# Reordering of the start-up phase: decay tables, first-block normalisation and FFN, and the zeroing of the attention buffers are spread through the weight quantisation

A Trainium2 kernel in raw Bass, reviewed for correctness before it was run.

## The reference

~~~python
import numpy as np
import jax
import jax.numpy as jnp
def _softmax(x, axis=-1):
    return jax.nn.softmax(x, axis=axis)
def _gelu(x):
    return jax.nn.gelu(x, approximate=True)
def _silu(x):
    return jax.nn.silu(x)
def _sigmoid(x):
    return jax.nn.sigmoid(x)
def _layernorm(x, axis=-1, eps=1e-05):
    m = jnp.mean(x, axis=axis, keepdims=True)
    v = jnp.var(x, axis=axis, keepdims=True)
    return (x - m) / jnp.sqrt(v + eps)
def _scatter_add(tgt, idx, src, axis=0):
    return tgt.at[idx].add(src)
def _segment_sum(src, seg, n):
    return jax.ops.segment_sum(src, seg, n)
kernel_name = 'mk_recurrent_d1_jaxref_r2_12dc44'
def setup_inputs(seed: int=0):
    np.random.seed(seed)
    _w = jnp.asarray
    def _L0_attn_setup():
        import jax, jax.numpy as jnp
        import numpy as np
        DIM = 1024
        HEADS = 16
        HEAD_DIM = DIM // HEADS
        CHUNK = 128
        B, N = (4, 1024)
        def _rmsnorm(x, w, eps):
            return x * jax.lax.rsqrt(jnp.mean(x * x, axis=-1, keepdims=True) + eps) * w
        def _weight_quant(w):
            scale = 1.0 / jnp.clip(jnp.mean(jnp.abs(w)), 1e-05, None)
            q = jnp.clip(jnp.round(w * scale), -1.0, 1.0) / scale
            return w + jax.lax.stop_gradient(q - w)
        def _forward(x, qkv_w, qkv_norm_w, proj_w, proj_norm_w, norm_w, s):
            Bb, Nn, C = x.shape
            H, D, T = (HEADS, HEAD_DIM, CHUNK)
            nc = Nn // T
            eps = jnp.finfo(x.dtype).eps
            scale = D ** (-0.5)
            h = _rmsnorm(x, qkv_norm_w, eps)
            qkv = h @ _weight_quant(qkv_w).T
            qkv = qkv.reshape(Bb, Nn, 3, H, D)
            q, k, v = (qkv[:, :, 0], qkv[:, :, 1], qkv[:, :, 2])
            def chunks(t):
                return t.reshape(Bb, nc, T, H, D).transpose(1, 0, 3, 2, 4)
            qc, kc, vc = (chunks(q), chunks(k), chunks(v))
            tt = jnp.arange(T, dtype=x.dtype)
            lam_t = jnp.exp(-s[:, None] * tt)
            lam_rev = jnp.exp(-s[:, None] * (T - tt))
            diff = tt[:, None] - tt[None, :]
            mask = jnp.where(diff >= 0, jnp.exp(-s[:, None, None] * diff), 0.0)
            lam_T = jnp.exp(-s * T)[:, None, None]
            def step(S, qkv_c):
                qi, ki, vi = qkv_c
                scores = jnp.einsum('bhtd,bhsd,hts->bhts', qi, ki, mask)
                intra = jnp.einsum('bhts,bhsd->bhtd', scores, vi)
                cross = jnp.einsum('bhtd,ht,bhde->bhte', qi, lam_t, S)
                o = scale * (intra + cross)
                kv = jnp.einsum('bhtd,ht,bhte->bhde', ki, lam_rev, vi)
                return (lam_T * S + kv, o)
            S0 = jnp.zeros((Bb, H, D, D), x.dtype)
            _, outs = jax.lax.scan(step, S0, (qc, kc, vc))
            out = outs.transpose(1, 0, 3, 2, 4).reshape(Bb, Nn, C)
            out = _rmsnorm(out, norm_w, 1e-06)
            out = _rmsnorm(out, proj_norm_w, eps) @ _weight_quant(proj_w).T
            return out
        key = jax.random.key(seed)
        ks = jax.random.split(key, 3)
        x = jax.random.normal(ks[0], (B, N, DIM), jnp.float32)
        bound = float(1.0 / np.sqrt(DIM))
        qkv_w = jax.random.uniform(ks[1], (3 * DIM, DIM), jnp.float32, -bound, bound)
        proj_w = jax.random.uniform(ks[2], (DIM, DIM), jnp.float32, -bound, bound)
        return {'x': x, 'qkv_w': qkv_w, 'qkv_norm_w': jnp.ones((DIM,), jnp.float32), 'proj_w': proj_w, 'proj_norm_w': jnp.ones((DIM,), jnp.float32), 'norm_w': jnp.ones((DIM,), jnp.float32), 's': jnp.full((HEADS,), 0.02, jnp.float32)}
    _L0_attn_in = _L0_attn_setup()
    def _L0_ffn_setup():
        import jax, jax.numpy as jnp
        import numpy as np
        B, S, D_IN, D_OUT = (4, 1024, 1024, 1024)
        EPS = 1e-10
        key = jax.random.key(seed)
        kx, kw, kb = jax.random.split(key, 3)
        x = jax.random.normal(kx, (B, S, D_IN), dtype=jnp.float32)
        weight = jax.random.normal(kw, (D_OUT, D_IN), dtype=jnp.float32) * 0.02
        bias = jax.random.normal(kb, (D_OUT,), dtype=jnp.float32) * 0.02
        return {'x': x, 'weight': weight, 'bias': bias}
    _L0_ffn_in = _L0_ffn_setup()
    _d = {'L0_attn_x': _L0_attn_in['x'], 'L0_attn_qkv_w': _L0_attn_in['qkv_w'], 'L0_attn_qkv_norm_w': _L0_attn_in['qkv_norm_w'], 'L0_attn_proj_w': _L0_attn_in['proj_w'], 'L0_attn_proj_norm_w': _L0_attn_in['proj_norm_w'], 'L0_attn_norm_w': _L0_attn_in['norm_w'], 'L0_attn_s': _L0_attn_in['s'], 'L0_ffn_weight': _L0_ffn_in['weight'], 'L0_ffn_bias': _L0_ffn_in['bias']}
    _x0 = _d['L0_attn_x']
    _d['L0_attn_x'] = jax.random.normal(jax.random.fold_in(jax.random.key(seed), 1), (4, 1024, 1024), dtype=_x0.dtype)
    del _x0
    return _d
def reference(L0_attn_x, L0_attn_qkv_w, L0_attn_qkv_norm_w, L0_attn_proj_w, L0_attn_proj_norm_w, L0_attn_norm_w, L0_attn_s, L0_ffn_weight, L0_ffn_bias):
    def _L0_attn_ref(x, qkv_w, qkv_norm_w, proj_w, proj_norm_w, norm_w, s):
        import jax, jax.numpy as jnp
        import numpy as np
        DIM = 1024
        HEADS = 16
        HEAD_DIM = DIM // HEADS
        CHUNK = 128
        B, N = (4, 1024)
        def _rmsnorm(x, w, eps):
            return x * jax.lax.rsqrt(jnp.mean(x * x, axis=-1, keepdims=True) + eps) * w
        def _weight_quant(w):
            scale = 1.0 / jnp.clip(jnp.mean(jnp.abs(w)), 1e-05, None)
            q = jnp.clip(jnp.round(w * scale), -1.0, 1.0) / scale
            return w + jax.lax.stop_gradient(q - w)
        def _forward(x, qkv_w, qkv_norm_w, proj_w, proj_norm_w, norm_w, s):
            Bb, Nn, C = x.shape
            H, D, T = (HEADS, HEAD_DIM, CHUNK)
            nc = Nn // T
            eps = jnp.finfo(x.dtype).eps
            scale = D ** (-0.5)
            h = _rmsnorm(x, qkv_norm_w, eps)
            qkv = h @ _weight_quant(qkv_w).T
            qkv = qkv.reshape(Bb, Nn, 3, H, D)
            q, k, v = (qkv[:, :, 0], qkv[:, :, 1], qkv[:, :, 2])
            def chunks(t):
                return t.reshape(Bb, nc, T, H, D).transpose(1, 0, 3, 2, 4)
            qc, kc, vc = (chunks(q), chunks(k), chunks(v))
            tt = jnp.arange(T, dtype=x.dtype)
            lam_t = jnp.exp(-s[:, None] * tt)
            lam_rev = jnp.exp(-s[:, None] * (T - tt))
            diff = tt[:, None] - tt[None, :]
            mask = jnp.where(diff >= 0, jnp.exp(-s[:, None, None] * diff), 0.0)
            lam_T = jnp.exp(-s * T)[:, None, None]
            def step(S, qkv_c):
                qi, ki, vi = qkv_c
                scores = jnp.einsum('bhtd,bhsd,hts->bhts', qi, ki, mask)
                intra = jnp.einsum('bhts,bhsd->bhtd', scores, vi)
                cross = jnp.einsum('bhtd,ht,bhde->bhte', qi, lam_t, S)
                o = scale * (intra + cross)
                kv = jnp.einsum('bhtd,ht,bhte->bhde', ki, lam_rev, vi)
                return (lam_T * S + kv, o)
            S0 = jnp.zeros((Bb, H, D, D), x.dtype)
            _, outs = jax.lax.scan(step, S0, (qc, kc, vc))
            out = outs.transpose(1, 0, 3, 2, 4).reshape(Bb, Nn, C)
            out = _rmsnorm(out, norm_w, 1e-06)
            out = _rmsnorm(out, proj_norm_w, eps) @ _weight_quant(proj_w).T
            return out
        return _forward(x, qkv_w, qkv_norm_w, proj_w, proj_norm_w, norm_w, s)
    def _L0_ffn_ref(x, weight, bias):
        import jax, jax.numpy as jnp
        import numpy as np
        B, S, D_IN, D_OUT = (4, 1024, 1024, 1024)
        EPS = 1e-10
        scale = jnp.mean(jnp.abs(weight))
        w_t = jnp.clip(jnp.round(weight / (scale + EPS)), -1.0, 1.0)
        w_ste = weight + jax.lax.stop_gradient(w_t * scale - weight)
        return jnp.einsum('bsi,oi->bso', x, w_ste) + bias
    x = L0_attn_x
    xn = _layernorm(x, axis=-1)
    s = _L0_attn_ref(xn, L0_attn_qkv_w, L0_attn_qkv_norm_w, L0_attn_proj_w, L0_attn_proj_norm_w, L0_attn_norm_w, L0_attn_s)
    g = _silu(_L0_ffn_ref(xn, L0_ffn_weight, L0_ffn_bias))
    x = x + s * g
    return x
_drawn_inputs = setup_inputs
def setup_inputs(seed=0):
    import zlib
    import numpy as np
    out = dict(_drawn_inputs(seed))
    spreads = {'L0_attn_qkv_norm_w': (1.0, 0.2),
     'L0_attn_proj_norm_w': (1.0, 0.6),
     'L0_attn_norm_w': (1.0, 0.6),
     'L0_attn_s': (0.019999999552965164, 0.6)}
    factors = {'L0_ffn_bias': 8.0}
    for name, (base, spread) in spreads.items():
        noise = np.random.default_rng([zlib.crc32(name.encode()), seed]).standard_normal(out[name].shape)
        drawn = base * np.exp(spread * noise) if base else spread * noise
        out[name] = jnp.asarray(drawn.astype(out[name].dtype))
    for name, factor in factors.items():
        out[name] = (out[name] * factor).astype(out[name].dtype)
    return out
~~~

## The kernel before

This version passed the check below.

Parts that the change does not touch are left out, as marked.

~~~python
from contextlib import ExitStack
import concourse.bass as bass
from concourse import mybir
ALU = mybir.AluOpType
ACT = mybir.ActivationFunctionType
AX_X = mybir.AxisListType.X
F32 = mybir.dt.float32
F32R = mybir.dt.float32r
F16 = mybir.dt.float16
F8 = mybir.dt.float8e4
P = 128
BANK = 512
T = 128
CHUNKS = 2
BT = CHUNKS * T
LN_EPS = 1e-5
NORM_EPS = 1e-6
F32_EPS = 2.0 ** -23
QKV_CLIP = 1e-5
FFN_EPS = 1e-10
MAGIC = 1.5 * 2.0 ** 23
Y_SCALE = 2.0 ** 10
class Stage:
    def __init__(self, nc, ctx, name, step=1):
        self.sem, self.step, self.count = ctx.enter_context(nc.semaphore(name)), step, 0
    def mark(self, instruction):
        instruction.then_inc(self.sem, self.step)
        self.count += self.step
        return self, self.count
# ... lines 30 to 40 left out
def program(nc, x, qkv_w, qkv_norm_w, proj_w, proj_norm_w, norm_w, decay, ffn_w, ffn_b, out):
    batch, seq, C = x.shape
    H = decay.shape[0]
    D = C // H
    NCB = C // P
    HALF = C // BANK
    CPH = NCB // HALF
    NB = batch * seq // BT
    NCHUNK = seq // T
    assert 2 * D == P and T == P and C == HALF * BANK and seq % BT == 0
    PR = NCB
    x_rows = x.rearrange("b n c -> (b n) c")
    out_rows = out.rearrange("b n c -> (b n) c")
    with ExitStack() as ctx:
        def sb(name, shape, dt=F32):
            return ctx.enter_context(nc.sbuf_tensor(name, shape, dt))
        def ps(name, shape):
            return ctx.enter_context(nc.psum_tensor(name, shape, F32))
        def stage(name, step=1):
            return Stage(nc, ctx, name, step)
        wait_for = Waits()
        def pe_wait(*m): wait_for("pe", nc.tensor, *m)
        def dve_wait(*m): wait_for("dve", nc.vector, *m)
        def act_wait(*m): wait_for("act", nc.scalar, *m)
        def pool_wait(*m): wait_for("pool", nc.gpsimd, *m)
        def sync_wait(*m): wait_for("sync", nc.sync, *m)
        pe, dve, act, pool, sync = nc.tensor, nc.vector, nc.scalar, nc.gpsimd, nc.sync
        last_on_pool = [None]
        def on_pool(stage, issue):
            pool_wait(last_on_pool[0])
            last_on_pool[0] = stage.mark(issue())
            return last_on_pool[0]
        qkv_q = sb("qkv_q", [P, NCB, 3 * C], F8)
        ffn_q = sb("ffn_q", [P, NCB, C], F8)
# ... lines 75 to 80 left out
        b_lo = sb("b_lo", [P, NCB, BT], F16)
        b_full = sb("b_full", [P, 2, CPH, P])
        gate = sb("gate", [P, CHUNKS, C])
        Q_OFF, K_OFF = 0, PR * BT * 2
        V_OFF = K_OFF + PR * BT
        O_OFF = V_OFF + CHUNKS * C
        QL_OFF = O_OFF
        ST_OFF = QL_OFF + 2 * C
        SM_OFF = ST_OFF + 2 * PR * P
        NSC = C // (2 * T)
        SQ_OFF = SM_OFF + NSC * 2 * T
        RAW = (SQ_OFF + 2 * BANK) // C
        arena = sb("arena", [P, RAW * C])
        o_hi = sb("o_hi", [P, CHUNKS, PR, T], F32R)
        o_lo = sb("o_lo", [P, CHUNKS, PR, T], F32R)
        q_diag = arena[:, Q_OFF:K_OFF].rearrange("p (r c t) -> p r c t", r=PR, c=CHUNKS)
        k_t = arena[:, K_OFF:V_OFF].rearrange("p (r t) -> p r t", r=PR)
        v_tok = arena[:, V_OFF:O_OFF].rearrange("p (c n) -> p c n", c=CHUNKS)
        q_decay = arena[:, QL_OFF:QL_OFF + C].rearrange("p (r t) -> p r t", r=PR)
        k_decay = arena[:, QL_OFF + C:QL_OFF + 2 * C]
        state = arena[:, ST_OFF:SM_OFF].rearrange("p (k r e) -> p k r e", k=2, r=PR)
        scores_m = arena[:, SM_OFF:SQ_OFF].rearrange("p (k t) -> p k t", k=NSC)
        sq = arena[:, SQ_OFF:RAW * C].rearrange("p (k r t) -> p k r t", k=2, r=CPH)
        raw = arena[:, :].rearrange("p (n c) -> p n c", c=C)
        sq_sum = sb("sq_sum", [P, 2, HALF, 2, T])
        mask = sb("mask", [P, H, T])
        lam_q = sb("lam_q", [P, PR, T])
        bias = sb("bias", [P, C])
        ident = sb("ident", [P, P])
        lam_k = sb("lam_k", [P, H])
        lam_T = sb("lam_T", [P, PR])
        s_tok = sb("s_tok", [P, H])
        s_pair = sb("s_pair", [P, PR])
        cols = sb("cols", [P, 3, NCB])
        peak = sb("peak", [P, 4])
        mean_sq = sb("mean_sq", [P, P])
        to_end = sb("to_end", [P, 1])
        mean_w = sb("mean_w", [P, 1])
        halves = sb("halves", [P, 4])
        wsum = sb("wsum", [P, 5 * NCB])
        wtot = sb("wtot", [P, 4])
        wscale = sb("wscale", [P, 12])
        ln = sb("ln", [P, 4, 24])
        og = sb("og", [P, 2, 4])
        NG = 3
        ring = ps("ring", [P, NG, BANK])
        score_ps = ps("score_ps", [P, 2, BANK])
        o_ps = ps("o_ps", [P, 2, CPH, T])
        kv_ps = ps("kv_ps", [P, PR, D])
        ring_free = [()] * NG
        ring_at = [0]
        def ring_bank():
            b = ring_at[0] % NG
            ring_at[0] += 1
            pe_wait(*ring_free[b])
            return b
        const_dma = [stage(f"const_dma{i}", 16) for i in range(7)]
        c_norm = [const_dma[i].mark(act.dma_start(cols[:, i, :], w.rearrange("(a p) -> p a", p=P), allow_slow_non_contiguous=True))
                  for i, w in enumerate((qkv_norm_w, norm_w, proj_norm_w))]
        c_bias = const_dma[3].mark(act.dma_start(bias[:, :], ffn_b.partition_broadcast(P)))
        c_stok = const_dma[4].mark(act.dma_start(s_tok[:, :], decay.partition_broadcast(P)))
        by_side = decay.rearrange("(r e) -> e r", e=2)
        c_spair = [const_dma[5 + e].mark(act.dma_start(s_pair[e * D:(e + 1) * D, :],
                                                       by_side[e].partition_broadcast(D), allow_slow_non_contiguous=True))
                   for e in range(2)]
        pool_const = stage("pool_const")
        dve_const = stage("dve_const")
        act_const = stage("act_const")
        m = on_pool(pool_const, lambda: pool.memset(ident[:, :], 0.0))
        pool_wait(m)
        ident_ready = on_pool(pool_const, lambda: pool.affine_select(
            out=ident[:, :], in_=ident[:, :], compare_op=ALU.not_equal, fill=1.0, base=0,
            pattern=[[-1, P]], channel_multiplier=1))
        diff = sq_sum[:, 0, 0, 0, :]
        t_row = sq_sum[:, 0, 0, 1, :]
        d_iota = on_pool(pool_const, lambda: pool.iota(diff, pattern=[[1, T]], base=0, channel_multiplier=-1,
                                           allow_small_or_imprecise_dtypes=True))
        t_iota = on_pool(pool_const, lambda: pool.iota(t_row, pattern=[[1, T]], base=0, channel_multiplier=0,
                                           allow_small_or_imprecise_dtypes=True))
        e_iota = on_pool(pool_const, lambda: pool.iota(to_end[:, :], pattern=[[1, 1]], base=T, channel_multiplier=-1,
                                           allow_small_or_imprecise_dtypes=True))
        ones_ready = dve_const.mark(dve.memset(mean_w[:, :], 1.0 / C))
        dve_const.mark(dve.memset(halves[:, 0:2], -0.5))
        dve_const.mark(dve.memset(halves[:, 2:3], 0.5))
        halves_ready = dve_const.mark(dve.memset(halves[:, 3:4], -0.5))
        def decay_tables():
            dve_wait(d_iota)
            d_pos = dve_const.mark(dve.tensor_scalar(diff, diff, 0.0, None, ALU.max))
            dve_wait(c_stok, *c_spair)
            dve_const.mark(dve.tensor_scalar(s_tok[:, :], s_tok[:, :], -1.0, None, ALU.mult))
            neg_s = dve_const.mark(dve.tensor_scalar(s_pair[:, :], s_pair[:, :], -1.0, None, ALU.mult))
            act_wait(d_pos, neg_s, t_iota, e_iota)
            for h in range(H):
                mask_exp = act_const.mark(act.activation(mask[:, h, :], diff, ACT.Exp, scale=s_tok[:, h:h + 1]))
            for r in range(PR):
                act_const.mark(act.activation(lam_q[:, r, :], t_row, ACT.Exp, scale=s_pair[:, r:r + 1]))
            act_const.mark(act.activation(lam_T[:, :], s_pair[:, :], ACT.Exp, scale=float(T)))
            tables_ready = act_const.mark(act.activation(lam_k[:, :], s_tok[:, :], ACT.Exp, scale=to_end[:, 0:1]))
            pool_wait(mask_exp)
            mask_ready = on_pool(pool_const, lambda: pool.affine_select(
                out=mask[:, :, :], in_=mask[:, :, :], compare_op=ALU.is_ge, fill=0.0, base=0,
                pattern=[[0, H], [1, T]], channel_multiplier=-1))
            return mask_ready, tables_ready
        def channel_weights():
            dve_wait(*c_norm)
            m = dve_const.mark(dve.tensor_reduce(peak[:, 0:1], cols[:, 0, :], AX_X, ALU.max,
                                                 apply_absolute_value=True))
            pool_wait(m)
            m = on_pool(pool_const, lambda: pool.partition_all_reduce(peak[:, 1:2], peak[:, 0:1], P, bass.bass_isa.ReduceOp.max))
            dve_wait(m)
            m = dve_const.mark(dve.tensor_scalar(peak[:, 2:3], peak[:, 1:2], 1e-30, None, ALU.max))
            dve_wait(m)
            m = dve_const.mark(dve.reciprocal(peak[:, 3:4], peak[:, 2:3]))
            dve_wait(m)
            dve_const.mark(dve.tensor_scalar(cols[:, 0, :], cols[:, 0, :], peak[:, 3:4], None, ALU.mult))
            m = dve_const.mark(dve.scalar_tensor_tensor(out=cols[:, 2, :], in0=cols[:, 2, :], scalar=float(D) ** -0.5,
                                                        in1=cols[:, 1, :], op0=ALU.mult, op1=ALU.mult))
            dve_wait(m)
            cols_ready = dve_const.mark(dve.tensor_tensor(cols[:, 1, :], cols[:, 1, :], cols[:, 1, :], ALU.mult))
            return cols_ready
        def over_tokens(col, n):
            return col.unsqueeze(2).to_broadcast([P, col.shape[1], n])
        w_dma = [stage(f"w_dma{i}", 16) for i in range(RAW)]
        w_abs = stage("w_abs")
        w_round = stage("w_round")
        w_clip = stage("w_clip")
        w_turned = stage("w_turned")
        w_out_act = stage("w_out_act")
        w_out_dve = stage("w_out_dve")
        w_total = stage("w_total")
        w_sum_ps = stage("w_sum_ps")
        raw_free = [None] * RAW
        rows_to_load, held = [], [False] * RAW
        slot_of, loaded_mark = {}, [None] * RAW
        def load_more():
            while rows_to_load and not held[rows_to_load[0][3]]:
                key, w, tile, slot = rows_to_load.pop(0)
                held[slot], slot_of[key] = True, slot
                sync_wait(raw_free[slot])
                loaded_mark[slot] = w_dma[slot].mark(sync.dma_start(raw[:, slot, :], w[tile * P:(tile + 1) * P, :]))
        def release(slot, mark):
            raw_free[slot], held[slot] = mark, False
            load_more()
        w_abs_act = stage("w_abs_act")
        junk_mark = [None]
        def sum_rows(key, col):
            slot = slot_of[key]
            if col % 2:
                act_wait(loaded_mark[slot], junk_mark[0])
                mark = junk_mark[0] = w_abs_act.mark(act.activation(
                    o_lo[:, 0, :, :].rearrange("p r t -> p (r t)"), raw[:, slot, :], ACT.Abs,
                    accum_out=wsum[:, col:col + 1]))
# ... lines 233 to 238 left out
        def matrix_mean(which, first, n, clip):
            dve_wait((w_abs, w_abs.count), (w_abs_act, w_abs_act.count))
            tot = w_total.mark(dve.tensor_reduce(wtot[:, which:which + 1], wsum[:, first:first + n], AX_X, ALU.add))
            b = ring_bank()
            pe_wait(tot, mean_all)
            summed = w_sum_ps.mark(pe.matmul(ring[:, b, 0:1], mean_sq[:, :], wtot[:, which:which + 1],
                                             start=True, stop=True))
            dve_wait(summed)
            scale, inv = wscale[:, 2 * which:2 * which + 1], wscale[:, 2 * which + 1:2 * which + 2]
            mark = w_total.mark(dve.tensor_scalar(scale, ring[:, b, 0:1], 1.0 / (n * P), clip, ALU.mult, ALU.max))
            ring_free[b] = (mark,)
            dve_wait(mark)
            mark = w_total.mark(dve.tensor_scalar(inv, scale, FFN_EPS if which == 0 else 0.0, None, ALU.add))
            dve_wait(mark)
            return w_total.mark(dve.reciprocal(inv, inv))
        turn = [0]
        turn_banks = [score_ps[:, 0, :], score_ps[:, 1, :]] + [o_ps[:, k, :, :].rearrange("p r t -> p (r t)") for k in range(2)]
        turn_free = [None] * len(turn_banks)
        w_round_pool = stage("w_round_pool")
        def round_rows(key, which, scaled):
            slot, inv = slot_of[key], wscale[:, 2 * which + 1:2 * which + 2]
            if slot % 2:
                pool_wait(scaled, loaded_mark[slot])
                rounded = on_pool(w_round_pool, lambda: pool.tensor_scalar(raw[:, slot, :], raw[:, slot, :], inv, MAGIC,
                                                                           ALU.mult, ALU.add))
            else:
                act_wait(scaled, loaded_mark[slot])
                rounded = w_round.mark(act.activation(raw[:, slot, :], raw[:, slot, :], ACT.Copy, scale=inv, bias=MAGIC))
            dve_wait(rounded)
            return w_clip.mark(dve.tensor_scalar(raw[:, slot, :], raw[:, slot, :], MAGIC - 1.0, MAGIC + 1.0,
                                                 ALU.max, ALU.min))
        def turn_rows(key, clipped, dest, tile):
            slot = slot_of[key]
            fits = None if dest is proj_q else False
            pe_wait(clipped, ident_ready)
            marks = []
            for half in range(HALF):
                into = turn[0] % len(turn_banks)
                bank = turn_banks[into]
                pe_wait(turn_free[into])
                for j in range(CPH):
                    cb = half * CPH + j
# ... lines 281 to 285 left out
                if turn[0] % 2:
                    act_wait(turned)
                    mark = w_out_act.mark(act.activation(to, bank, ACT.Copy, bias=-MAGIC, saturate=fits))
                else:
# ... lines 290 to 295 left out
        AHEAD = 2
        def quantise(name, tiles, which, scaled, dest, after=lambda n, ready: None):
            clipped, ready = {}, {}
            for n in range(len(tiles) + AHEAD):
# ... lines 300 to 314 left out
        QKV_TILES = 3 * NCB
# ... lines 316 to 325 left out
        FREE_FROM = 3 * PR * BT // C
# ... lines 327 to 366 left out
        put_off = []
        def catch_up(left=0):
            while len(put_off) > left:
                put_off.pop(0)()
        def norm_stats(i, c):
            k = ln[:, (i % 2) * CHUNKS + c, :]
            src = xt[:, i % 2, c, :]
# ... lines 374 to 382 left out
            m = st_ln.mark(dve.scalar_tensor_tensor(out=b, in0=a.to_broadcast([P, 2]), scalar=F32_EPS,
                                                    in1=var.to_broadcast([P, 2]), op0=ALU.mult, op1=ALU.add))
            pool_wait(m, halves_ready, ffn_scaled)
            m = on_pool(st_lnp, lambda: pool.tensor_tensor(k[:, 17:20], k[:, 14:17], halves[:, 0:3], ALU.pow))
            pool_wait(m)
            rho = on_pool(st_lnp, lambda: pool.tensor_scalar(k[:, 20:21], k[:, 18:19], Y_SCALE, None, ALU.mult))
            m = on_pool(st_lnp, lambda: pool.tensor_tensor(k[:, 21:22], k[:, 17:18], k[:, 19:20], ALU.mult))
            pool_wait(m)
            beta = on_pool(st_lnp, lambda: pool.tensor_tensor(k[:, 22:23], k[:, 21:22], wscale[:, 6:7], ALU.mult))
            done["rho", i, c], done["beta", i, c] = rho, beta
        def normalise(i, c):
            k = ln[:, (i % 2) * CHUNKS + c, :]
            dve_wait(done["rho", i, c], done.get("y_read"))
            done["y", i, c] = st_y.mark(dve.tensor_scalar(y[:, :], xt[:, i % 2, c, :], k[:, 12:13], k[:, 20:21],
                                                          ALU.subtract, ALU.mult))
        def turn_y(i, c, half):
            pe_wait(done["y", i, c], ident_ready)
            ts = slice(c * T, (c + 1) * T)
            hs = slice(half * CPH, (half + 1) * CPH)
# ... lines 402 to 408 left out
            full = b_full[:, half, :, :]
            act_wait(turned, done.get(("ffn", i - 1, c)))
            a_done = st_ahi.mark(act.activation(a_hi[:, hs, ts], bank, ACT.Copy))
            dve_wait(a_done, cols_ready, done.get(("b_lo", half)))
# ... lines 413 to 415 left out
            done["a", i, c] = m
            act_wait(wide, done.get(("v_ps", i - 1, c)))
            b_done = st_bhi.mark(act.activation(b_hi[:, hs, ts], full, ACT.Copy))
            def rest():
# ... lines 420 to 422 left out
            put_off.append(rest)
        def ffn(i, c, half):
            ts = slice(c * T, (c + 1) * T)
            cs = slice(half * BANK, (half + 1) * BANK)
            pe_wait(done["a", i, c], *ffn_weights)
            b = ring_bank()
            for cb in range(NCB):
# ... lines 430 to 439 left out
            ring_free[b] = (z,)
            act_wait(z)
            done["gate", i, c, half] = st_gate.mark(act.activation(gate[:, c, cs], gate[:, c, cs], ACT.Silu))
        def project_qk(i, j):
            pe_wait(*(done["b", i, c] for c in range(CHUNKS)), *qkv_ready[2 * j], *qkv_ready[2 * j + 1])
            b = ring_bank()
            for e in range(2):
# ... lines 447 to 451 left out
            summed = st_qk.mark(ins)
            act_wait(summed, alpha_ready)
            if 2 * j < PR:
                act_wait(done.get(("scores", i - 1, CHUNKS - 1)), done.get(("q_decay", i - 1, CHUNKS - 1, HALF - 1)),
                         raw_free[j])
                for e in range(2):
# ... lines 458 to 462 left out
            else:
                r = 2 * j - PR
                act_wait(done.get(("scores", i - 1, CHUNKS - 1)), done.get(("k_turned", i - 1)),
                         raw_free[(K_OFF + r * BT) // C])
                bank = ring[:, b, :].rearrange("p (r t) -> p r t", r=2)
# ... lines 468 to 470 left out
        def project_v(i, c, half):
            per_half = BANK // P
            first_tile = 2 * NCB + half * per_half
            ts = slice(c * T, (c + 1) * T)
            pe_wait(*(m for t in range(first_tile, first_tile + per_half) for m in qkv_ready[t]))
            b = ring_bank()
            cs = slice(half * BANK, (half + 1) * BANK)
# ... lines 478 to 482 left out
            summed = st_v_ps.mark(ins)
            act_wait(summed, alpha_ready, done.get(("o", i - 1, c, HALF - 1)), raw_free[V_OFF // C + c])
            m = st_v.mark(act.activation(v_tok[:, c, cs], ring[:, b, :], ACT.Copy, scale=wscale[:, 7:8]))
            ring_free[b] = (m,)
            done["v", i, c] = m
            done["v_ps", i, c] = summed
        def decay_q(i, c, half):
# ... lines 490 to 492 left out
            hs = slice(half * CPH, (half + 1) * CPH)
            pool_wait(done["q", i, half], tables_ready, done.get(("q_decay_read", half)))
            for e in range(2):
                rows = slice(e * D, (e + 1) * D)
# ... lines 497 to 500 left out
        def attention(i, c, beside):
# ... lines 502 to 506 left out
            def scores(r):
                k = at["score"]
                at["score"] += 1
                pe_wait(done["k", i], done["q", i, 0], done["q", i, 1], done.get(("score_free", k % 2)))
                summed = st_sc.mark(pe.matmul(score_ps[:, k % 2, 0:2 * T], k_t[:, r, ts], q_diag[:, r, c, :],
                                              start=True, stop=True))
                done["scores", i, c] = summed
                dve_wait(summed, mask_ready, done.get(("masked_read", k % NSC)))
                m = st_scm.mark(dve.tensor_tensor(scores_m[:, k % NSC, :].rearrange("p (e t) -> p e t", e=2),
                                                  score_ps[:, k % 2, 0:2 * T].rearrange("p (e t) -> p e t", e=2),
# ... lines 517 to 519 left out
            def turn_k():
                for half in range(HALF):
# ... lines 522 to 525 left out
                    heads = 2 * CPH
                    dve_wait(turned, tables_ready, done.get("kv"))
                    m = st_kl.mark(dve.tensor_tensor(
                        k_decay[:, half * BANK:(half + 1) * BANK].rearrange("p (h d) -> p h d", d=D),
# ... lines 530 to 534 left out
            def update_state():
                pe_wait(done["k_decay"], done["v", i, c], done.get("kv_free"))
                for r in range(PR):
                    for e in range(2):
# ... lines 539 to 542 left out
            def decay_state(cross_before):
# ... lines 544 to 546 left out
                for e in range(2):
                    rows, cs = slice(e * D, (e + 1) * D), slice(e * D, (e + 1) * D)
                    pool_wait(done["state"], cross_before, tables_ready)
                    marks.append(on_pool(st_sd, lambda: pool.tensor_tensor(
                        state[rows, new, :, cs], state[rows, old, :, cs],
                        lam_T[rows, :].unsqueeze(2).to_broadcast([D, PR, D]), ALU.mult)))
                return marks
            def add_state(decayed, cross_before):
                for e in range(2):
                    rows, cs = slice(e * D, (e + 1) * D), slice(e * D, (e + 1) * D)
                    to = state[rows, new, :, cs]
                    if first:
                        dve_wait(done["kv"], state_zero, cross_before)
                        m = st_s.mark(dve.tensor_copy(to, kv_ps[rows, :, :]))
                    else:
# ... lines 562 to 564 left out
            def outputs(r):
                k = at["o"]
                half, slot = r // CPH, r % CPH
                if slot == 0:
                    pe_wait(*done.get(("o_free", k % 2), ()))
                if not first:
                    pe_wait(done["q_decay", i, c, half], done["state"])
                    done["cross"] = st_o.mark(pe.matmul(o_ps[:, k % 2, slot, :], state[:, old, r, :],
                                                        q_decay[:, r, :], start=True, stop=False,
                                                        skip_group_check=True))
                    done["q_decay_read", half] = done["cross"]
                buf, m = masked[r]
                pe_wait(m, done["v", i, c])
                for e in range(2):
                    ins = pe.matmul(o_ps[e * D:(e + 1) * D, k % 2, slot, :],
# ... lines 580 to 589 left out
                o = o_ps[:, k % 2, :, :]
                act_wait(summed, done.get("sq_read"))
                squared = st_sq.mark(act.activation(sq[:, 0, :, :], o, ACT.Square, scale=float(D) ** -0.5))
                act_wait(done.get(("proj", i - 1, c)), cols_ready)
                for j in range(CPH):
                    hi = st_ohi.mark(act.activation(o_hi[:, c, half * CPH + j, :], o[:, j, :], ACT.Copy,
                                                    scale=cols[:, 2, half * CPH + j:half * CPH + j + 1]))
                def split():
                    dve_wait(hi)
                    for j in range(CPH):
                        r2 = half * CPH + j
                        lo = st_olo.mark(dve.scalar_tensor_tensor(
                            out=o_lo[:, c, r2, :], in0=o[:, j, :], scalar=cols[:, 2, r2:r2 + 1],
                            in1=o_hi[:, c, r2, :].bitcast(F32), op0=ALU.mult, op1=ALU.subtract))
                    done["o_free", k % 2] = (lo,)
                    done["o_lo_c", i, c] = lo
                def sum_squares():
                    dve_wait(squared, done.get("sq_read"))
                    weighted = st_on.mark(dve.tensor_tensor(sq[:, 1, :, :], sq[:, 0, :, :],
                                                            over_tokens(cols[:, 1, hs], T), ALU.mult))
                    dve_wait(weighted, done.get(("sq_total", c)))
                    for kind in range(2):
# ... lines 612 to 618 left out
            if not last:
                decayed = decay_state(cross_before)
                turn_k()
            for r in range(PR):
                for step in beside.get(r, ()):
                    step()
                if r == 2 and not last:
                    update_state()
                if r == 5 and not last:
                    add_state(decayed, cross_before)
                outputs(r)
                if r + 2 < PR:
                    scores(r + 2)
                if put_off:
                    put_off.pop(0)()
                if c + 1 < CHUNKS and r % CPH == CPH - 1:
                    decay_q(i, c + 1, r // CPH)
            if not last:
                done["state"] = done["state_next"]
                at["state"] += 1
        def output_scale(i, c):
            b = ring_bank()
            pe_wait(done["red_c", i, c], ones_ready)
            for kind in range(2):
                for half in range(HALF):
                    ins = pe.matmul(ring[:, b, kind:kind + 1], sq_sum[:, c, half, kind, :], mean_w[:, :],
                                    start=(half == 0), stop=(half == HALF - 1))
            done["sq_total", c] = summed = st_ss.mark(ins)
            k = og[:, c, :]
            dve_wait(summed, done.get(("out_half", c)))
            m = st_gs.mark(dve.tensor_scalar(k[:, 0:1], ring[:, b, 0:1], NORM_EPS, None, ALU.add))
            dve_wait(m)
            m = st_gs.mark(dve.scalar_tensor_tensor(out=k[:, 1:2], in0=k[:, 0:1], scalar=F32_EPS,
                                                    in1=ring[:, b, 1:2], op0=ALU.mult, op1=ALU.add))
            ring_free[b] = (m,)
            pool_wait(m, halves_ready, proj_scaled)
            m = on_pool(st_gp, lambda: pool.tensor_tensor(k[:, 2:3], k[:, 1:2], halves[:, 3:4], ALU.pow))
            pool_wait(m)
            done["gamma", i, c] = on_pool(st_gp, lambda: pool.tensor_tensor(k[:, 3:4], k[:, 2:3], wscale[:, 4:5], ALU.mult))
        def project_out(i, c, half):
            k = og[:, c, :]
            cs = slice(half * BANK, (half + 1) * BANK)
            pe_wait(done["o_lo_c", i, c], *proj_weights)
            b = ring_bank()
            for cb in range(NCB):
                for part in (o_hi, o_lo):
                    ins = pe.matmul(ring[:, b, :], part[:, c, cb, :], proj_q[:, cb, cs],
                                    start=(cb == 0 and part is o_hi), stop=(cb == NCB - 1 and part is o_lo))
            summed = st_pr.mark(ins)
            done["proj", i, c] = summed
            dve_wait(summed, done["gamma", i, c], done["gate", i, c, half])
            m = st_m.mark(dve.scalar_tensor_tensor(out=gate[:, c, cs], in0=ring[:, b, :], scalar=k[:, 3:4],
                                                   in1=gate[:, c, cs], op0=ALU.mult, op1=ALU.mult))
            ring_free[b] = (m,)
            done["out_half", c] = m
            pool_wait(m)
            o = xt[:, i % 2, c, cs]
            done["out", i, c] = on_pool(st_add, lambda: pool.tensor_tensor(o, o, gate[:, c, cs], ALU.add))
            if half < HALF - 1:
                return
            sync_wait(done["out", i, c])
            row = (i * CHUNKS + c) * T
            stored[i, c] = out_dma[i % 2][c].mark(sync.dma_start(out_rows[row:row + T, :], xt[:, i % 2, c, :]))
            if i + 2 < NB:
                load_x(i + 2, c)
        for t in range(NCB):
            sum_rows(("ffn", t), t)
        inv_ffn = matrix_mean(0, 0, NCB, 0.0)
        dve_wait(inv_ffn)
        ffn_scaled = w_total.mark(dve.tensor_scalar(wscale[:, 6:7], wscale[:, 0:1], 1.0 / Y_SCALE, None, ALU.mult))
        cols_ready = channel_weights()
        def sum_proj(n, ready):
            if n >= AHEAD:
                sum_rows(("proj", n - AHEAD), NCB + n - AHEAD)
        ffn_weights = quantise("ffn", range(NCB), 0, inv_ffn, ffn_q, sum_proj)
        for c in range(CHUNKS):
            norm_stats(0, c)
        normalise(0, 0)
        for t in range(NCB - AHEAD, NCB):
            sum_rows(("proj", t), NCB + t)
        inv_proj = proj_scaled = matrix_mean(2, NCB, NCB, QKV_CLIP)
        for c in range(CHUNKS):
            for half in range(HALF):
                turn_y(0, c, half)
            catch_up()
            if c == 0:
                normalise(0, 1)
        to_sum = [("qkv_sum", t) for t in summed_first] + [("qkv", t) for t in kept]
        qkv_summed = [0]
        def sum_qkv():
            sum_rows(to_sum[qkv_summed[0]], 2 * NCB + qkv_summed[0])
            qkv_summed[0] += 1
        def between(n, ready):
            sum_qkv()
            if n % 2:
                ffn(0, n // 2 // HALF, n // 2 % HALF)
        proj_weights = quantise("proj", range(NCB), 2, inv_proj, proj_q, between)
        mask_ready, tables_ready = decay_tables()
        while qkv_summed[0] < QKV_TILES:
            sum_qkv()
        for c in range(CHUNKS):
            load_x(1, c)
        inv_qkv = matrix_mean(1, 2 * NCB, QKV_TILES, QKV_CLIP)
        dve_wait(inv_qkv)
        m = w_total.mark(dve.tensor_tensor(wscale[:, 8:9], wscale[:, 2:3], peak[:, 2:3], ALU.mult))
        dve_wait(m)
        alpha_ready = w_total.mark(dve.tensor_scalar(wscale[:, 7:8], wscale[:, 8:9], 1.0 / Y_SCALE, None, ALU.mult))
        qkv_ready = {}
        BEHIND = 2
        def project_beside(n, ready):
            qkv_ready.update(ready)
            if n % 2 and BEHIND <= n < 2 * NCB + BEHIND:
                project_qk(0, (n - 1 - BEHIND) // 2)
        quantise("qkv", range(QKV_TILES), 1, inv_qkv, qkv_q, project_beside)
        for half in range(HALF):
            project_v(0, 0, half)
        dve_wait((w_turned, w_turned.count))
        state_zero = dve_const.mark(dve.memset(state, 0.0))
        for e in range(2):
            rows = slice(e * D, (e + 1) * D)
            q_pad_ready = dve_const.mark(dve.memset(q_diag[rows, :, :, (1 - e) * T:(2 - e) * T], 0.0))
        pe_wait(q_pad_ready)
        for i in range(NB):
            more = i + 1 < NB
            for j in range(PR):
                if i > 0:
                    project_qk(i, j)
                    catch_up(max(0, 1 - j))
                    if j == 1:
                        output_scale(i - 1, 1)
                    if j in (2, 4):
                        project_out(i - 1, 1, j // 2 - 1)
                if j in (PR // 2, PR // 2 + 1):
                    decay_q(i, 0, j - PR // 2)
            if more:
                norm_stats(i + 1, 0)
                normalise(i + 1, 0)
            if i > 0:
                for half in range(HALF):
                    project_v(i, 0, half)
            during = [{r: [] for r in range(PR)} for c in range(CHUNKS)]
            for half in range(HALF):
                if i > 0:
                    for c in range(CHUNKS):
                        during[c][2 * half].append(lambda c=c, h=half: ffn(i, c, h))
                during[0][4 + 2 * half].append(lambda h=half: project_v(i, 1, h))
                during[1][4 + 2 * half].append(lambda h=half: project_out(i, 0, h))
            during[1][3].append(lambda: output_scale(i, 0))
            if more:
                during[0][1].append(lambda: norm_stats(i + 1, 1))
                during[0][5].append(lambda: turn_y(i + 1, 0, 0))
                during[0][7].append(lambda: turn_y(i + 1, 0, 1))
                during[1][1].append(lambda: normalise(i + 1, 1))
                during[1][3].append(lambda: turn_y(i + 1, 1, 0))
                during[1][5].append(lambda: turn_y(i + 1, 1, 1))
            for c in range(CHUNKS):
                attention(i, c, during[c])
            catch_up(HALF)
        catch_up()
        output_scale(NB - 1, 1)
        for half in range(HALF):
            project_out(NB - 1, 1, half)
        for i in (NB - 2, NB - 1):
            for c in range(CHUNKS):
                sync_wait(stored[i, c])
_INS = ["L0_attn_x", "L0_attn_qkv_w", "L0_attn_qkv_norm_w", "L0_attn_proj_w", "L0_attn_proj_norm_w",
        "L0_attn_norm_w", "L0_attn_s", "L0_ffn_weight", "L0_ffn_bias"]
def kernel(**inputs):
# ... lines 787 to 791 left out
    for name in _INS:
        a = np.ascontiguousarray(inputs[name])
        arrays[f"in_{name}"] = a
        args.append(nc.dram_tensor(f"in_{name}", a.shape, mybir.dt.from_np(a.dtype), kind="ExternalInput").ap())
    shape = arrays["in_L0_attn_x"].shape
    args.append(nc.dram_tensor("out_0", shape, F32, kind="ExternalOutput").ap())
    program(nc, *args)
    result = run_bass_kernel_spmd(nc, [arrays], core_ids=[0])
    return result.results[0]["out_0"]
~~~

## The change

The start-up work is spread out so that no engine sits behind one long serial stretch. The first block's layer norm and transposes run beside the proj quantisation, its FFN runs beside the qkv sums and the start of the qkv quantisation, and the decay tables are cut into ten steps run beside the qkv tiles. The zero padding of `q_diag` is written during the qkv quantisation, once its weight slots are free. The zeroing of `state` moves from the Vector engine to Pool, so the first attention chunk can start sooner.

~~~diff
--- before.py
+++ after.py
@@ -163,25 +163,26 @@
         dve_const.mark(dve.memset(halves[:, 0:2], -0.5))
         dve_const.mark(dve.memset(halves[:, 2:3], 0.5))
         halves_ready = dve_const.mark(dve.memset(halves[:, 3:4], -0.5))
         def decay_tables():
-            dve_wait(d_iota)
-            d_pos = dve_const.mark(dve.tensor_scalar(diff, diff, 0.0, None, ALU.max))
-            dve_wait(c_stok, *c_spair)
-            dve_const.mark(dve.tensor_scalar(s_tok[:, :], s_tok[:, :], -1.0, None, ALU.mult))
-            neg_s = dve_const.mark(dve.tensor_scalar(s_pair[:, :], s_pair[:, :], -1.0, None, ALU.mult))
-            act_wait(d_pos, neg_s, t_iota, e_iota)
-            for h in range(H):
-                mask_exp = act_const.mark(act.activation(mask[:, h, :], diff, ACT.Exp, scale=s_tok[:, h:h + 1]))
-            for r in range(PR):
+            def start():
+                dve_wait(d_iota, c_stok, *c_spair)
+                dve_const.mark(dve.tensor_scalar(diff, diff, 0.0, None, ALU.max))
+                dve_const.mark(dve.tensor_scalar(s_tok[:, :], s_tok[:, :], -1.0, None, ALU.mult))
+                neg_s = dve_const.mark(dve.tensor_scalar(s_pair[:, :], s_pair[:, :], -1.0, None, ALU.mult))
+                act_wait(neg_s, t_iota, e_iota)
+                act_const.mark(act.activation(lam_T[:, :], s_pair[:, :], ACT.Exp, scale=float(T)))
+                act_const.mark(act.activation(lam_k[:, :], s_tok[:, :], ACT.Exp, scale=to_end[:, 0:1]))
+            def decays(r):
+                for h in (2 * r, 2 * r + 1):
+                    act_const.mark(act.activation(mask[:, h, :], diff, ACT.Exp, scale=s_tok[:, h:h + 1]))
                 act_const.mark(act.activation(lam_q[:, r, :], t_row, ACT.Exp, scale=s_pair[:, r:r + 1]))
-            act_const.mark(act.activation(lam_T[:, :], s_pair[:, :], ACT.Exp, scale=float(T)))
-            tables_ready = act_const.mark(act.activation(lam_k[:, :], s_tok[:, :], ACT.Exp, scale=to_end[:, 0:1]))
-            pool_wait(mask_exp)
-            mask_ready = on_pool(pool_const, lambda: pool.affine_select(
-                out=mask[:, :, :], in_=mask[:, :, :], compare_op=ALU.is_ge, fill=0.0, base=0,
-                pattern=[[0, H], [1, T]], channel_multiplier=-1))
-            return mask_ready, tables_ready
+            def cut():
+                pool_wait((act_const, act_const.count))
+                on_pool(pool_const, lambda: pool.affine_select(
+                    out=mask[:, :, :], in_=mask[:, :, :], compare_op=ALU.is_ge, fill=0.0, base=0,
+                    pattern=[[0, H], [1, T]], channel_multiplier=-1))
+            return [start] + [lambda r=r: decays(r) for r in range(PR)] + [cut]
         def channel_weights():
             dve_wait(*c_norm)
             m = dve_const.mark(dve.tensor_reduce(peak[:, 0:1], cols[:, 0, :], AX_X, ALU.max,
                                                  apply_absolute_value=True))
@@ -690,31 +691,32 @@
         def sum_proj(n, ready):
             if n >= AHEAD:
                 sum_rows(("proj", n - AHEAD), NCB + n - AHEAD)
         ffn_weights = quantise("ffn", range(NCB), 0, inv_ffn, ffn_q, sum_proj)
-        for c in range(CHUNKS):
-            norm_stats(0, c)
-        normalise(0, 0)
         for t in range(NCB - AHEAD, NCB):
             sum_rows(("proj", t), NCB + t)
         inv_proj = proj_scaled = matrix_mean(2, NCB, NCB, QKV_CLIP)
-        for c in range(CHUNKS):
-            for half in range(HALF):
-                turn_y(0, c, half)
-            catch_up()
-            if c == 0:
-                normalise(0, 1)
         to_sum = [("qkv_sum", t) for t in summed_first] + [("qkv", t) for t in kept]
         qkv_summed = [0]
         def sum_qkv():
             sum_rows(to_sum[qkv_summed[0]], 2 * NCB + qkv_summed[0])
             qkv_summed[0] += 1
         def between(n, ready):
             sum_qkv()
-            if n % 2:
-                ffn(0, n // 2 // HALF, n // 2 % HALF)
+            catch_up()
+            c = 2 * n // NCB
+            step = n % (NCB // CHUNKS)
+            if step == 0:
+                norm_stats(0, c)
+                normalise(0, c)
+            elif step - 1 < HALF:
+                turn_y(0, c, step - 1)
         proj_weights = quantise("proj", range(NCB), 2, inv_proj, proj_q, between)
-        mask_ready, tables_ready = decay_tables()
+        catch_up()
+        for half in range(HALF):
+            for t in range(CPH):
+                sum_qkv()
+            ffn(0, 0, half)
         while qkv_summed[0] < QKV_TILES:
             sum_qkv()
         for c in range(CHUNKS):
             load_x(1, c)
@@ -724,21 +726,32 @@
         dve_wait(m)
         alpha_ready = w_total.mark(dve.tensor_scalar(wscale[:, 7:8], wscale[:, 8:9], 1.0 / Y_SCALE, None, ALU.mult))
         qkv_ready = {}
         BEHIND = 2
+        tables = decay_tables()
+        q_pad_ready = []
+        ffn(0, 1, 0)
         def project_beside(n, ready):
             qkv_ready.update(ready)
+            if n % 2 and tables:
+                tables.pop(0)()
+            if n == 1:
+                ffn(0, 1, 1)
+            if n == PR + 1:
+                for e in range(2):
+                    rows = slice(e * D, (e + 1) * D)
+                    dve_wait(*raw_free[:PR // 2])
+                    m = dve_const.mark(dve.memset(q_diag[rows, :, :, (1 - e) * T:(2 - e) * T], 0.0))
+                q_pad_ready.append(m)
             if n % 2 and BEHIND <= n < 2 * NCB + BEHIND:
                 project_qk(0, (n - 1 - BEHIND) // 2)
         quantise("qkv", range(QKV_TILES), 1, inv_qkv, qkv_q, project_beside)
+        mask_ready, tables_ready = (pool_const, pool_const.count), (act_const, act_const.count)
         for half in range(HALF):
             project_v(0, 0, half)
-        dve_wait((w_turned, w_turned.count))
-        state_zero = dve_const.mark(dve.memset(state, 0.0))
-        for e in range(2):
-            rows = slice(e * D, (e + 1) * D)
-            q_pad_ready = dve_const.mark(dve.memset(q_diag[rows, :, :, (1 - e) * T:(2 - e) * T], 0.0))
-        pe_wait(q_pad_ready)
+        pool_wait((w_turned, w_turned.count))
+        state_zero = on_pool(pool_const, lambda: pool.memset(state, 0.0))
+        pe_wait(*q_pad_ready)
         for i in range(NB):
             more = i + 1 < NB
             for j in range(PR):
                 if i > 0:
~~~

## The check

The check is the build for the chip, then a run in the instruction-level simulator with its race detector on. The run must end, and the outputs must be finite and agree with the reference within bounds. The ways it can end:

A. it passes
B. a data race: two accesses to the same memory (SBUF, PSUM or DRAM) that nothing orders, a PSUM bank conflict among them
C. a semaphore race: a wait that different increments can meet, or an increment or clear that is not ordered with a wait and can change what the wait sees
D. deadlock or hang: instructions wait on each other for ever, whether the build finds the cycle, the simulator stops, or the run times out
E. NaN or inf turns up in an output or on the way
F. wrong values: finite, but they differ from the reference by more than the check allows
G. a read of memory that was never written or still holds another tile's data, or an access out of bounds
H. the build refuses the kernel: no space, an operand or instruction that the hardware rules do not allow, or a check of the builder such as low-precision accumulation
I. the chip stops the program with an error

## The review, before the run

Geometry: C=1024, PR=NCB=8, BT=256, D=64. The arena has 14 slots of 1024 words: `q_diag` is slots 0–3, `k_t` 4–5, `v_tok` 6–7, `q_decay` 8, `k_decay` 9, `state` 10–11, `scores_m` 12 and `sq` 13.

**Early `q_diag` padding (least trusted).** The memset runs at `n == PR + 1`, which is 9, while later tiles are still being quantised.
- It waits on `*raw_free[:PR // 2]`, slots 0–3, which is exactly 4096 words.
- Those marks must be the final releases. The unchanged `project_qk(0, j)` runs at n=2j+3, writes slot j and waits on `raw_free[j]`. The passing version therefore already needed slots 0–3 final by n=3, 5, 7 and 9.
- ACT fills rows e at columns e; the memset takes rows e at columns 1−e, so the bytes are disjoint.
- PE waits on `*q_pad_ready` before any score matmul. The list holds the second memset's mark, and its count covers the first.

**DVE no longer waits on all of `w_turned`.** Every later arena writer needs another order after PE's weight transposes.
- `q_decay`: Pool now waits on `(w_turned, w_turned.count)` itself.
- `state`: the same Pool wait precedes the memset. The first `add_state` waits on `state_zero`. Later decays are on Pool, chained by `on_pool`.
- `k_decay`, `scores_m` and `sq`: their writers wait on later PE marks (`turned`, `summed`). The Trainium skill's "TensorE: Matmul & The Clock Gate" says matmuls complete in program order, so those marks cover the transposes.
- `v_tok`: ACT waits on `raw_free[V_OFF // C + c]`.

**PSUM banks shared by `turn_rows` and attention.** The first scores and outputs into `score_ps` and `o_ps` have no `score_free` or `o_free` mark. PE has already run `project_v(0, 0, half)` for both halves, waiting on `qkv_ready` for tiles 16–23. That covers the last ACT and DVE evacuation of all four turn banks. The old DVE memset wait is not needed for this.

**Decay tables.** The list has 1+8+1=10 steps. The 24 callbacks give 12 odd n, so `start` runs at 1, `decays` at 3–17 and `cut` at 19.
- The snapshots `(pool_const, pool_const.count)` and `(act_const, act_const.count)` are taken after the loop and include every step.
- `act_wait(neg_s, ...)` covers the `diff` and `s_tok` writes, since `dve_const` counts only DVE instructions in order.
- `cut` waits for all 26 table activations. `diff` and `t_row` live in `sq_sum`, which DVE overwrites in attention only after waiting on `mask_ready`, so ACT's reads are finished.
- No visible caller needs `tables_ready` or `mask_ready` before they are assigned.

**First block in `between`.** n=0 and 4 run `norm_stats` and `normalise`; n=1, 2 and 5, 6 run `turn_y`.
- `normalise(0, 1)` waits on `y_read` from chunk 0.
- `catch_up()` runs before each step, so each `b_lo` remainder is issued before its `b_full` half is reused. The `catch_up()` at n=7 leaves `done["b", 0, 1]` set before `project_qk`.

**FFN.** All four calls remain: (0,0), (0,1), (1,0) and (1,1). Each follows its `done["a", 0, c]` and precedes `turn_y(1, c)`, which waits on `ffn`. Ring banks still rotate through `ring_free`.

**Loads.** The `sum_qkv` order against releases is unchanged: 8, then 4+4, then 8. `slot_of` is populated as before, and the Sync queue gets the same loads.

**Semaphores and deadlock.** No stage is added and each touched stage has one incrementing engine. Every wait names an instruction already emitted, so a cycle cannot form.

**Pool ordering.** The Trainium skill's "GPSIMD Engine Reference" warns that consecutive Pool instructions are not a barrier between its cores. The new memset and `cut` both go through `on_pool`, which waits on the previous Pool mark.

**Numerics.** The same operations act on the same values. Off-diagonal `state` blocks and `q_diag` pads are still zero before use.

The remaining doubt is in omitted lines: the slot map and the exact callback range of `quantise`.

A 0.89, B 0.05, C 0.01, D 0.01, E 0.005, F 0.015, G 0.01, H 0.008, I 0.002

Forecast: A

## The result

The version passed the check.

## Why

Two runs decide: the version before passed and so did this one. No variant with a wait removed is shown, so each slip below is not run.

**`q_diag` padding.** The memset moved from after the quantisation to callback n=9, while weight tiles are still in flight. It is ordered by the `dve_wait(turned)` in `turn_rows`, which by then covers the marks that `dve_wait(*raw_free[:PR // 2])` names. `q_diag` is 8 · 256 · 2 = 4096 words, or slots 0–3, so four marks are the right number. They are also the final ones: `project_qk(0, j)` is unchanged, runs at n=2j+3 and waits on `raw_free[j]`, so slot 3 already had to be final at n=9 in the passing version. The slice `[:PR // 2 - 1]` would drop slot 3 from this wait. A callback several tiles earlier could pick up an older mark. `pe_wait(*q_pad_ready)` keeps the score matmuls behind the memsets.

**Loss of the wide DVE wait.** `dve_wait((w_turned, w_turned.count))` used to ask that DVE be behind every weight transpose, which the `dve_wait(turned)` in `turn_rows` already ensures. Pool, which now zeroes `state` and later writes `q_decay`, has its own `pool_wait((w_turned, w_turned.count))`. Without it the memset on slots 10–11 could run while PE still read rows there. The visible DVE and ACT writers of slots 9, 12 and 13 wait on later PE marks (`turned`, `summed`), or on ACT's `squared`, which follows such a mark, and PE finishes its matmuls in order. `v_tok` waits on `raw_free[V_OFF // C + c]`.

**Shared PSUM banks.** `q_pad_ready` used to come after every DVE evacuation of the turn banks; now it comes midway. `project_v(0, 0, half)` closes this: its `pe_wait` takes `qkv_ready` for tiles 16–19 and then 20–23. With two half-tiles per tile, the last four uses of the four banks are tiles 22 and 23. PE therefore cannot reach `score_ps` or `o_ps` before they are drained.

**Decay tables.** Ten steps are popped at odd n: `start` at 1, `decays` at 3 to 17, `cut` at 19. The 24 callbacks offer twelve odd n. `cut` waits for the whole `act_const` count, 2 + 8 · 3 = 26 activations in the visible code. The snapshots are taken after `quantise` returns, so `(pool_const, pool_const.count)` includes the cut and `(act_const, act_const.count)` every table. Snapshots taken before the loop would leave the tables and the cut out of `tables_ready` and `mask_ready`.

**First block.** At n=0 and 4 `between` normalises a chunk, at 1–2 and 5–6 it transposes it. `catch_up()` runs before each step and once after the loop. All four `ffn(0, …)` calls remain, each after its chunk's transposes.

**Numbers.** The operations and operands are the same. `state` and the `q_diag` pads are zeroed before use, by Pool and DVE respectively.

**Not settled.** The bodies of `quantise` and `turn_rows`, the slot assignment, and the writer of `sq_sum` in `sum_squares` are partly left out. The passing run supports the orderings inferred there but does not show them line by line. No timing is shown, so whether the change is faster is open.

## On a chip

No chip run is shown, so values and timing on hardware stay open. The Trainium skill's "ScalarE: Activation LUTs" gives a measured `exp` error of up to 165 ULP and about 2.7 µs for each switch to another function set. The code issues `ACT.Silu` for the FFN close to the `ACT.Exp` steps, so both the decay values and the cost of that placement need a measurement.

## The review in hindsight

The forecast was right. The deciding step was: "The passing version therefore already needed slots 0–3 final by n=3, 5, 7 and 9." It uses an unchanged consumer in a passing version to infer that the marks read at n=9 are the last ones, although the release code is left out.

The second strong step was to list the arena writers that had lost the wide DVE wait and find a later PE mark, a slot mark or Pool's own wait for each. The PSUM argument through `qkv_ready` was also needed, because `q_pad_ready` no longer follows the last evacuations.

One doubt was wider than necessary. The review left "the exact callback range of `quantise`" open, but visible code nearly fixes it for eight tiles. `sum_proj` sums tile n − AHEAD, and the loop after it sums `range(NCB - AHEAD, NCB)`. Those cover each tile once only if n takes each value from 2 to 7 once and none above 7. The old `between` also needed n=7 for its fourth `ffn` call. By the same rule 24 tiles give 24 callbacks, which is the number the table count relies on.

The statement about who overwrites `sq_sum` rests partly on left-out lines and was given without that mark.

## What to carry to other kernels

When one wide wait is removed or moved, list every buffer and PSUM bank it happened to protect, and name the narrower wait that now covers each one. When work is spread over loop callbacks, count the callbacks against the steps and take the `(stage, count)` snapshot only after the last step has been issued. If a slot is reused earlier than before, look for an unchanged consumer in a passing version that already needed the same slot free by that trip; that is evidence about the mark, and the new writer's engine still has to be ordered after it, for example by its own wait on that mark or on a later one that covers it.
